# A change to a kernel

A Trainium2 kernel in raw Bass. Each change is traced through the code before it is run; then its result is given, and at the end why.

## The inputs

From the reference program:

~~~python
kernel_name = 'mk_decoder_preln_d1_seqx_r2_9893c3'
~~~

The reference program's inputs, by name, type and shape:

~~~text
x: float32 [8, 512, 512]
ctx_1024: float32 [8, 512, 512]
L0_attn_queries: float32 [4, 128, 512]
L0_attn_combiners: float32 [4, 512, 128]
L0_xattn_Wq: float32 [512, 512]
L0_xattn_bq: float32 [512]
L0_xattn_Wk: float32 [512, 512]
L0_xattn_bk: float32 [512]
L0_xattn_Wv: float32 [512, 512]
L0_xattn_bv: float32 [512]
L0_ffn_router_w: float32 [512, 16]
L0_ffn_router_b: float32 [16]
L0_ffn_w_gate: float32 [16, 512, 704]
L0_ffn_w_up: float32 [16, 512, 704]
L0_ffn_w_down: float32 [16, 704, 512]
L0_ffn_sw_gate: float32 [512, 704]
L0_ffn_sw_up: float32 [512, 704]
L0_ffn_sw_down: float32 [704, 512]
~~~

## The kernel

This version passes the check below. Parts that the changes do not touch are left out, as marked.

~~~python
from contextlib import ExitStack
import concourse.bass as bass
from concourse import mybir
F32 = mybir.dt.float32
F32R = mybir.dt.float32r
BF16 = mybir.dt.bfloat16
I32 = mybir.dt.int32
U32 = mybir.dt.uint32
ALU = mybir.AluOpType
ACT = mybir.ActivationFunctionType
AX_X = mybir.AxisListType.X
P = 128
B, S, D = 8, 512, 512
NT = S // P
NC = D // P
H = NC
N = B * S
E, K, F = 16, 2, 704
CAP = -(-5 * N * K // (4 * E))
ET = CAP // P
NSLOT = E * ET
FC = -(-F // P)
FH = F - (FC - 1) * P
GU = 2 * (FC - 1) + 1
WC = GU + FC
PAD = CAP
EPS = 1e-5
SCALE = float(D) ** -0.5
BANKS = 8
ROWS = 98
XS = 3
def three_pass(pe, out, parts, between=()):
    last = None
    todo = []
    for lh, ll, rh, rl in parts:
        todo += [(lh, rh), (lh, rl), (ll, rh)]
    for i, (left, right) in enumerate(todo):
        last = pe.matmul(out, left, right, start=(i == 0), stop=(i == len(todo) - 1))
        if i % 3 == 2 and between:
            between.pop(0)()
    return last
def build(nc, a):
    Y = nc.dram_tensor("tokens_normed", (N + PAD, D), F32, kind="Internal").ap()
    with ExitStack() as ctx:
        def sb(name, shape, dt):
            return ctx.enter_context(nc.sbuf_tensor(name, shape, dt))
        base, _ = nc.bump_sbuf(ROWS * D * 4)
        placed = []
        def at(row, shape, dt=F32):
            placed.append(row)
            return nc.alloc_sbuf_tensor_at(f"buffer{len(placed)}", [P] + shape, dt, offset=base + int(row * D * 4))
        shared = {
# ... lines 53 to 55 left out
            "ps": [ctx.enter_context(nc.psum_tensor(f"ps{i}", [P, 512], F32)) for i in range(BANKS)],
# ... lines 57 to 59 left out
def phase1(nc, ctx, a, Y, shared, at):
# ... lines 61 to 63 left out
    def sb(name, shape, dt):
        return ctx.enter_context(nc.sbuf_tensor(name, shape, dt))
    def sem(name):
        return ctx.enter_context(nc.semaphore(name))
    BANK = {"Y1T": (0, 1, 2, 3), "V": (4, 5, 6, 7), "Y2T": (0, 1, 2, 3), "L": (0,), "Q": (4, 5, 6, 7),
# ... lines 69 to 71 left out
    LAST_BANK = {"Y2T": (5, 6, 7, 4), "L": (4,), "X": (5,), "Z": (4,)}
    def bank_of(step, b, i=0):
        return ps[(LAST_BANK if b == B - 1 and step in LAST_BANK else BANK)[step][i]]
    s_mm = {k: ctx.enter_context(nc.semaphore(f"s_mm_{k}")) for k in BANK}
    s_ev = {k: ctx.enter_context(nc.semaphore(f"s_ev_{k}")) for k in BANK}
    def filled(eng, step, b, i=0):
        eng.wait_ge(s_mm[step], len(BANK[step]) * b + i + 1)
    def drained(eng, step, b, i=0):
        if 0 <= b < B:
            eng.wait_ge(s_ev[step], len(BANK[step]) * b + i + 1)
    WH, WL = at(22, [NC, D], F32R), at(26, [NC, D], F32R)
    VWH, VWL = at(30, [NC, D], F32R), at(34, [NC, D], F32R)
    QT = at(0, [H, H, P])
    CT = at(4, [H, H * P])
# ... lines 86 to 90 left out
    before = sb("before", [P, P], BF16)
# ... lines 92 to 100 left out
    G = at(12, [H * P])
    M = at(13, [H * P])
# ... lines 103 to 141 left out
    s_bkb, s_init, s_wh, s_whi = sem("s_bkb"), sem("s_init"), sem("s_wh"), sem("s_whi")
# ... lines 143 to 152 left out
    s_zero, s_pad = sem("s_zero"), sem("s_pad")
    s_dve = sem("s_dve")
    s_count, s_cnt = sem("s_count"), sem("s_cnt")
    def sync(sp):
        def load_x(b):
            if b >= XS:
                sp.wait_ge(s_out, 16 * (b - XS + 1))
            sp.dma_start(x[b % XS][:], a["x"][b].rearrange("(t p) d -> p t d", p=P)).then_inc(s_x[b % XS], 16)
        load_x(0)
        for dst, src in ((bias_col[:, 0:NC], a["bq"].rearrange("(c p) -> p c", p=P)),
                         (bias_col[:, NC:2 * NC], a["bk"].rearrange("(c p) -> p c", p=P)),
                         (bv_all[:], a["bv"].partition_broadcast(P)),
                         (rb_all[:], a["rb"].partition_broadcast(P)),
                         (rw[:], a["rw"].rearrange("(c p) e -> p c e", p=P))):
            with nc.allow_non_contiguous_dma(reason="a few columns of biases"):
                sp.dma_start(dst, src).then_inc(s_small, 16)
        sp.dma_start(prob[:], a["WqT"].rearrange("(c p) n -> p c n", p=P)).then_inc(s_wraw[0], 16)
        sp.dma_start(wk_raw[:], a["WkT"].rearrange("(c p) n -> p c n", p=P)).then_inc(s_wraw[1], 16)
        sp.dma_start(y2[:], a["Wv"].rearrange("(c p) n -> p c n", p=P)).then_inc(s_wraw[2], 16)
        sp.dma_start(CT[:], a["CT"]).then_inc(s_w, 16)
        sp.dma_start(QT[:], a["QT"]).then_inc(s_w, 16)
        load_x(1)
        load_x(2)
        def step(name, b):
            if name == "C":
                if b >= 1:
                    sp.wait_ge(s_cl, NC * b)
                sp.dma_start(craw[:], a["ctxT"][b].rearrange("(c p) k -> p c k", p=P)).then_inc(s_c, 16)
            if name == "PV":
                rows = slice(b * S, (b + 1) * S)
                sp.wait_ge(s_y2, NT * (b + 1))
                sp.wait_ge(s_yout, 16 * b)
                sp.dma_start(Y[rows, :].rearrange("(t p) d -> p t d", p=P), y2[:]).then_inc(s_yout, 16)
                sp.wait_ge(s_base, NT * (b + 1))
                sp.wait_ge(s_out, 16 * b)
                sp.dma_start(out[rows, :].rearrange("(t p) d -> p t d", p=P), x[b % XS][:]).then_inc(s_out, 16)
                if b + XS < B:
                    load_x(b + XS)
        return step
    def gpsimd(pool):
        n_pool = [0]
        def link(ins):
            n_pool[0] += 1
            ins.then_inc(s_pool, 1)
            pool.wait_ge(s_pool, n_pool[0])
        link(pool.memset(ident[:], 0.0))
        pool.affine_select(out=ident[:], in_=ident[:], compare_op=ALU.not_equal, fill=1.0, base=0,
                           pattern=[[-1, P]], channel_multiplier=1).then_inc(s_const, 1)
        link(pool.memset(before[:], 1.0))
        pool.affine_select(out=before[:], in_=before[:], compare_op=ALU.is_gt, fill=0.0, base=0,
                           pattern=[[1, P]], channel_multiplier=-1).then_inc(s_const, 1)
        pool.memset(ones[:], 1.0).then_inc(s_const, 1)
        pool.memset(count[:], 0.0).then_inc(s_const, 1)
        pool.memset(slot_list[:], 0.0).then_inc(s_const, 1)
        pool.memset(magic[:], 0x5F3759E0).then_inc(s_const, 1)
        pool.iota(iota_lo[:], [[1, P]], 0, 0, True).then_inc(s_const, 1)
        pool.iota(iota_e[:], [[1, E]], 0, 0, True).then_inc(s_const, 1)
        pool.iota(token_no[:], [[P, B * NT]], 0, 1, True).then_inc(s_const, 1)
        pool.iota(pad_no[:], [[0, E], [P, ET]], N, 1, True).then_inc(s_const, 1)
        pool.memset(vh[:, 0, :].bitcast(F32), 0.0).then_inc(s_zero, 1)
        pool.wait_ge(s_zero, 1)
        for dst in (Y, out):
            pool.dma_start(dst[N:N + PAD, :].rearrange("(t p) d -> p t d", p=P),
                           vh[:, 0, :].bitcast(F32).unsqueeze(1).to_broadcast([P, PAD // P, D])).then_inc(s_pad, 16)
        pool.wait_ge(s_pad, 32)
        def step(name, b):
            if name == "C":
                if b >= 1:
                    filled(pool, "SC", b - 1, NT - 1)
                for c in range(NC):
                    pool.wait_ge(s_ch, NC * b + c + 1)
                    pool.tensor_tensor(cl[:, c, :], craw[:, c, :], ch[:, c, :].bitcast(F32),
                                       ALU.subtract).then_inc(s_cl, 1)
            if name == "PV":
                for t in range(NT):
                    pool.wait_ge(s_y2, NT * b + t + 1)
                    pool.tensor_tensor(x[b % XS][:, t, :], x[b % XS][:, t, :], y2[:, t, :],
                                       ALU.add).then_inc(s_base, 1)
            if name == "LN1":
                for t in range(NT):
                    pool.wait_ge(s_y1, NT * b + t + 1)
                    pool.tensor_tensor(x[b % XS][:, t, :], x[b % XS][:, t, :], bv_all[:], ALU.add)\
                        .then_inc(s_xb, 1)
        return step
    def scalar(act):
        def copy(dst, src):
            return act.activation(dst, src, ACT.Copy)
        def normalise(k, dst, b, done):
            act.wait_ge(s_stat[k], b + 1)
            for t in range(NT):
                act.activation(dst[:, t, :], x[b % XS][:, t, :], ACT.Identity, bias=shift[k][:, t:t + 1],
                               scale=rstd[k][:, t:t + 1]).then_inc(done, 1)
        def normalise_x2(b):
            if b >= 1:
                act.wait_ge(s_yout, 16 * b)
                act.wait_ge(s_base, NT * b)
                filled(act, "Y2T", b - 1, NC - 1)
            normalise(2, y2, b, s_y2)
        def step(name, b):
# ... lines 252 to 256 left out
            if name == "T":
                for q in range(H):
                    filled(act, "T", b, q)
                    bank = bank_of("T", b, q)
                    copy(y[:, q, :], bank[:]).then_inc(s_ev["T"], 1)
            if name == "M":
                filled(act, "M", b)
                bank = bank_of("M", b, 0)
                copy(M[:], bank[:]).then_inc(s_ev["M"], 1)
            if name == "LN1":
                filled(act, "M", b)
# ... lines 268 to 270 left out
            if name == "INIT":
                act.wait_ge(s_wraw[2], 16)
                for c in range(NC):
                    copy(VWH[:, c, :], y2[:, c, :]).then_inc(s_wh, 1)
                for c in range(NC):
                    filled(act, "W", 0, c)
                    bank = bank_of("W", b, c)
                    copy(WH[:, c, :], bank[:]).then_inc(s_whi, 1)
            if name == "Y1T":
                for c in range(NC):
                    filled(act, "Y1T", b, c)
                    bank = bank_of("Y1T", b, c)
                    copy(y1h[:, c, :], bank[:]).then_inc(s_y1h, 1)
            if name == "Y2T":
                for c in range(NC):
                    filled(act, "Y2T", b, c)
                    bank = bank_of("Y2T", b, c)
                    copy(prob[:, c, :], bank[:]).then_inc(s_ev["Y2T"], 1)
            if name == "L":
                act.wait_ge(s_lg, b + 1)
# ... lines 291 to 299 left out
            if name == "G":
                filled(act, "G", b)
                bank = bank_of("G", b, 0)
                copy(G[:], bank[:]).then_inc(s_ev["G"], 1)
                for c in range(NC):
                    filled(act, "YT", b, c)
                    bank = bank_of("YT", b, c)
                    copy(yT[:, c, :], bank[:]).then_inc(s_ev["YT"], 1)
            if name == "SC":
                for t in range(NT):
# ... lines 310 to 314 left out
            if name == "PT":
                for c in range(NT):
                    filled(act, "PT", b, c)
                    bank = bank_of("PT", b, c)
                    copy(ph[:, c, :], bank[:]).then_inc(s_ph, 1)
            if name == "C":
                act.wait_ge(s_c, 16 * (b + 1))
                if b >= 1:
                    filled(act, "SC", b - 1, NT - 1)
                for c in range(NC):
                    copy(ch[:, c, :], craw[:, c, :]).then_inc(s_ch, 1)
            if name == "V":
                for t in range(NT):
                    filled(act, "V", b, t)
                    bank = bank_of("V", b, t)
                    copy(vh[:, t, :], bank[:]).then_inc(s_vh, 1)
                    if t == 1 and b >= 1:
                        normalise_x2(b - 1)
        return step
    def vector(dve):
        n_dve = [0]
        def link(ins):
            n_dve[0] += 1
            ins.then_inc(s_dve, 1)
            dve.wait_ge(s_dve, n_dve[0])
        def inverse_deviation(k):
            link(dve.tensor_scalar(veps[:], mv[:, :, 1], EPS, None, ALU.add))
            link(dve.tensor_scalar(rstd[k][:].bitcast(I32), veps[:].bitcast(I32), 1, -1,
                                   ALU.logical_shift_right, ALU.bitwise_xor))
            link(dve.tensor_tensor(rstd[k][:].bitcast(I32), rstd[k][:].bitcast(I32), magic[:], ALU.add))
            for _ in range(3):
                link(dve.tensor_tensor(rt[:], rstd[k][:], rstd[k][:], ALU.mult))
                link(dve.scalar_tensor_tensor(rt[:], rt[:], -0.5, veps[:], ALU.mult, ALU.mult))
                link(dve.scalar_tensor_tensor(rstd[k][:], rt[:], 1.5, rstd[k][:], ALU.add, ALU.mult))
        def deviations(k, b, used):
            src = x[b % XS]
            for t in range(NT):
                last = dve.bn_stats(stats[:, t, :], src[:, t, :])
            link(last)
            for t in range(NT):
                last = dve.bn_aggr(mv[:, t, :], stats[:, t, :])
            link(last)
            dve.wait_ge(used, NT * b)
            inverse_deviation(k)
            dve.scalar_tensor_tensor(shift[k][:], mv[:, :, 0], -1.0, rstd[k][:], ALU.mult, ALU.mult)\
                .then_inc(s_stat[k], 1)
# ... lines 361 to 365 left out
        def step(name, b):
            if name == "INIT":
                for c in range(NC):
                    dve.wait_ge(s_wh, c + 1)
                    last = dve.tensor_tensor(VWL[:, c, :], y2[:, c, :], VWH[:, c, :].bitcast(F32), ALU.subtract)
                last.then_inc(s_wh, 1)
                for c in range(NC):
                    dve.wait_ge(s_whi, c + 1)
                    filled(dve, "W", 0, c)
                    bank = bank_of("W", b, c)
                    dve.tensor_tensor(WL[:, c, :], bank[:], WH[:, c, :].bitcast(F32), ALU.subtract).then_inc(s_ev["W"], 1)
                filled(dve, "KR", 0)
                bank = bank_of("KR", b, 0)
# ... lines 379 to 394 left out
            if name == "V":
                for t in range(NT):
                    dve.wait_ge(s_vh, NT * b + t + 1)
                    bank = bank_of("V", b, t)
                    dve.tensor_tensor(vl[:, t, :], bank[:], vh[:, t, :].bitcast(F32), ALU.subtract)\
                        .then_inc(s_ev["V"], 1)
            if name == "KROW":
# ... lines 402 to 410 left out
            if name == "Y1T":
                for c in range(NC):
                    dve.wait_ge(s_y1h, NC * b + c + 1)
                    filled(dve, "Y1T", b, c)
                    bank = bank_of("Y1T", b, c)
                    dve.tensor_tensor(y1l[:, c, :], bank[:], y1h[:, c, :].bitcast(F32), ALU.subtract).then_inc(s_ev["Y1T"], 1)
            if name == "Q":
                for c in range(NC):
# ... lines 419 to 421 left out
                    dve.scalar_tensor_tensor(ql[:, c, :], bank[:], qbias[:, 2 * c:2 * c + 1],
                                                   qh[:, c, :].bitcast(F32), ALU.add, ALU.subtract).then_inc(s_ev["Q"], 1)
            if name == "SC":
                dve.wait_ge(s_krow, b + 1)
                for t in range(NT):
# ... lines 427 to 430 left out
                    dve.tensor_scalar(nbias[:, t:t + 1], mr[:, t:t + 1], krow[:, t:t + 1], -SCALE,
                                      ALU.subtract, ALU.mult).then_inc(s_nb, 1)
            if name == "PT":
                for c in range(NT):
                    dve.wait_ge(s_ph, NT * b + c + 1)
                    filled(dve, "PT", b, c)
                    bank = bank_of("PT", b, c)
                    dve.tensor_tensor(pl[:, c, :], bank[:], ph[:, c, :].bitcast(F32), ALU.subtract).then_inc(s_ev["PT"], 1)
            if name == "PV":
                drained(dve, "SC", b, NT - 1)
# ... lines 441 to 508 left out
            if name == "ONEHOT":
# ... lines 510 to 512 left out
                for n in range(K * NT):
                    k, t = divmod(n, NT)
                    hi = slot_hi[:, k, t:t + 1]
                    dve.tensor_scalar(oh_lo[n][:], iota_lo[:], slot_lo[:, k, t:t + 1], None,
                                      ALU.is_equal).then_inc(s_oh, 1)
                    dve.tensor_scalar(oh_hi[n][:, 0:NSLOT], iota_lo[:, 0:NSLOT], hi,
                                      idw[:, k, t:t + 1], ALU.is_equal, ALU.mult).then_inc(s_oh, 1)
                    dve.tensor_scalar(oh_hi[n][:, NSLOT:2 * NSLOT], iota_lo[:, 0:NSLOT], hi,
                                      gate[:, k, t:t + 1], ALU.is_equal, ALU.mult).then_inc(s_oh, 1)
            if name == "Z":
# ... lines 523 to 526 left out
                if b == B - 1:
                    dve.tensor_tensor(slot_index[:], slot_list[:, 0:NSLOT], pad_no[:], ALU.add)\
                        .then_inc(s_index, 1)
        return step
    def tensor(pe):
        def f32_group(out, pairs):
            for i, (left, right) in enumerate(pairs):
                last = pe.matmul(out, left, right, start=(i == 0), stop=(i == len(pairs) - 1))
            return last
        def transposes(step, b, src, c):
            for t in range(NT):
                last = pe.transpose(bank_of(step, b, c)[:, t * P:(t + 1) * P], src[:, t, c * P:(c + 1) * P],
                                    ident[:])
            last.then_inc(s_mm[step], 1)
        def logit_products(b):
            def product(t, c):
                ins = pe.matmul(bank_of("L", b)[:, t * E:(t + 1) * E], prob[:, c, t * P:(t + 1) * P], rw[:, c, :],
                                start=(c == 0), stop=(c == NC - 1))
                if (t, c) == (NT - 1, NC - 1):
                    ins.then_inc(s_mm["L"], 1)
            return [lambda t=t, c=c: product(t, c) for t in range(NT) for c in range(NC)]
        pe.wait_ge(s_const, 10)
        def step(name, b):
# ... lines 550 to 569 left out
            if name == "V":
                if b == 0:
                    pe.wait_ge(s_wh, NC + 1)
                pe.wait_ge(s_cl, NC * (b + 1))
                drained(pe, "PV", b - 1, 3)
                drained(pe, "A", b, 2)
                for t in range(NT):
                    if t == 1:
                        drained(pe, "Z", b - 2)
                    cols = slice(t * P, (t + 1) * P)
                    three_pass(pe, bank_of("V", b, t)[:], [(ch[:, c, cols], cl[:, c, cols], VWH[:, c, :], VWL[:, c, :])
                                                           for c in range(NC)]).then_inc(s_mm["V"], 1)
            if name == "Y1T":
# ... lines 583 to 587 left out
            if name == "Y2T":
                pe.wait_ge(s_y2, NT * (b + 1))
                for c in range(NC):
                    drained(pe, "Y1T", b + 1, c)
                    if b == B - 1 and c == 0:
                        drained(pe, "Z", b - 1)
                    transposes("Y2T", b, y2, c)
            if name == "Q":
                drained(pe, "Y1T", b, NC - 1)
                if b == 0:
                    drained(pe, "W", 0, NC - 1)
                    drained(pe, "QB", 0)
                logits = logit_products(b - 1) if b >= 1 else []
                for c in range(NC):
                    drained(pe, "V", b, c)
                    if c == 1 and b >= 1:
                        drained(pe, "Y2T", b - 1, NC - 1)
                    cols = slice(c * P, (c + 1) * P)
                    three_pass(pe, bank_of("Q", b, c)[:], [(WH[:, j, cols], WL[:, j, cols], y1h[:, j, :], y1l[:, j, :])
                                                           for j in range(NC)],
                               logits if c > 0 else []).then_inc(s_mm["Q"], 1)
                while logits:
                    logits.pop(0)()
            if name == "L" and b == B - 1:
                drained(pe, "Y2T", b, NC - 1)
                for product in logit_products(b):
                    product()
            if name == "G":
# ... lines 616 to 621 left out
                for q in range(H):
                    cols = slice(q * P, (q + 1) * P)
                    last = f32_group(bank_of("G", b)[:, cols], [(y[:, t, cols], y[:, t, cols]) for t in range(NT)])
                last.then_inc(s_mm["G"], 1)
                drained(pe, "Q", b - 1, 1)
# ... lines 627 to 637 left out
            if name == "SC":
                drained(pe, "Q", b, NC - 1)
                drained(pe, "YT", b + 1, 3)
                for t in range(NT):
                    cols = slice(t * P, (t + 1) * P)
                    three_pass(pe, bank_of("SC", b, t)[:], [(qh[:, c, cols], ql[:, c, cols], ch[:, c, :], cl[:, c, :])
                                                            for c in range(NC)]).then_inc(s_mm["SC"], 1)
            if name == "X":
# ... lines 646 to 652 left out
            if name == "M":
                drained(pe, "T", b, H - 1)
                for h in range(H):
                    cols = slice(h * P, (h + 1) * P)
                    last = f32_group(bank_of("M", b)[:, cols], [(QT[:, h, q, :], y[:, q, cols]) for q in range(H)])
                last.then_inc(s_mm["M"], 1)
            if name == "PT":
# ... lines 660 to 663 left out
            if name == "A":
# ... lines 665 to 668 left out
                for t in range(NT):
                    if t == NT - 1:
                        drained(pe, "PT", b - 1, 0)
                    for h in range(H):
                        cols = slice(h * P, (h + 1) * P)
                        last = pe.matmul(bank_of("A", b, t)[:, cols], yT[:, h, t * P:(t + 1) * P], M[:, cols],
                                         start=True, stop=True)
                    last.then_inc(s_mm["A"], 1)
            if name == "PV":
                drained(pe, "PT", b, NT - 1)
                for t in range(NT):
                    cols = slice(t * P, (t + 1) * P)
                    three_pass(pe, bank_of("PV", b, t)[:], [(ph[:, c, cols], pl[:, c, cols], vh[:, c, :], vl[:, c, :])
                                                            for c in range(NT)]).then_inc(s_mm["PV"], 1)
            if name == "Z":
# ... lines 684 to 688 left out
                last.then_inc(s_mm["Z"], 1)
        return step
    return {"sync": sync, "gpsimd": gpsimd, "scalar": scalar, "vector": vector, "tensor": tensor,
            "filled": filled, "drained": drained, "s_cl": s_cl, "s_krow": s_krow, "s_xb": s_xb, "s_base": s_base,
            "s_yout": s_yout, "s_out": s_out, "s_index": s_index}
def phase2(nc, ctx, a, Y, shared, at, attn):
    out = a["out"]
    ident, slot_list, slot_index = shared["ident"], shared["slot_list"], shared["slot_index"]
    filled, drained = attn["filled"], attn["drained"]
    RING = 22
    RAW = 6
    TMP = 3
    def sem(name):
        return ctx.enter_context(nc.semaphore(name))
    ps = shared["ps"]
    gate_bank = [ps[0], ps[2]]
    up_bank = [ps[1], ps[3]]
    down_bank = [ps[4], ps[5]]
    x_bank = [ps[6], ps[7]]
    wraw = [at(i, [D]) for i in range(RAW)]
    wh = [at(6 + 2 * i, [D], F32R) for i in range(RING)]
    wl = [at(7 + 2 * i, [D], F32R) for i in range(RING)]
    xn = [at(52, [ET, D]), at(84, [ET, D])]
    xh, xl = at(57, [NC, CAP], F32R), at(62, [NC, CAP], F32R)
    hh, hl = at(68, [FC, CAP], F32R), at(75.5, [FC, CAP], F32R)
    silu = [at(row, [512]) for row in (50, 67, 83)]
    ht = [at(row, [512]) for row in (96, 97, 51)]
    ost = at(89, [ET, D])
    s_zero, s_raw = sem("t_zero"), [sem(f"t_raw{i}") for i in range(RAW)]
    s_wh, s_wl = sem("t_wh"), sem("t_wl")
    s_xn = [sem("t_xn0"), sem("t_xn1")]
    s_xg = [sem("t_xg0"), sem("t_xg1")]
    s_xT, s_xh, s_xl = sem("t_xT"), sem("t_xh"), sem("t_xl")
    s_gu, s_silu, s_ht, s_hh, s_hl = sem("t_gu"), sem("t_silu"), sem("t_ht"), sem("t_hh"), sem("t_hl")
    s_down, s_ost = sem("t_down"), sem("t_ost")
    s_add = [sem(f"t_add{i}") for i in range(ET)]
    groups = [(0, g, NT, g == B - 1) for g in range(B)] + [(1 + e, e, ET, True) for e in range(E)]
    NG = len(groups)
    tiles_of = [tiles for _, _, tiles, _ in groups]
    tiles_before = [sum(tiles_of[:g]) for g in range(NG + 1)]
    def cuts(g):
        n = tiles_of[g] * P
        return [(0, n)] if n <= 512 else [(0, n // 2), (n // 2, n // 2)]
    units = [(g, c, j) for g in range(NG) for c in range(FC) for j in range(len(cuts(g)))]
    unit_no = {u: n for n, u in enumerate(units)}
    n_chunks = (1 + E) * WC
    FIRST = 14
    ahead = {"V": [("WEIGHTS", (0, 2))], "Q": [("WEIGHTS", (2, 6)), ("WEIGHTS", (6, 8))], "SC": [("LOAD", 0)],
             "PT": [("TOKENS", 0), ("WEIGHTS", (8, FIRST))]}
    order = []
    for i in range(-1, B):
# ... lines 740 to 747 left out
        for name, b in steps:
            if 0 <= b < (1 if name == "INIT" else B):
                order.append((name, b))
            if i == B - 1:
                order += ahead.get(name, [])
    router = {(0, 2): [("Y2T", B - 1)], (0, 3): [("L", B - 1)], (0, 5): [("X", B - 1)],
              (1, 1): [("ONEHOT", B - 1)], (1, 2): [("Z", B - 1)]}
    def ring_slot_free(eng, n):
        if n < 4:
            filled(eng, "A", B - 1, NT - 1)
        elif n < 6:
            eng.wait_ge(attn["s_cl"], NC * B)
        elif n < 8:
            eng.wait_ge(attn["s_out"], 16 * (B - 2))
        elif n < 16:
            filled(eng, "Q", B - 1, NC - 1)
        elif n < 18:
            filled(eng, "Y1T", B - 1, NC - 1)
            eng.wait_ge(attn["s_krow"], B)
        elif n < 20:
            filled(eng, "Z", B - 1)
        else:
            eng.wait_ge(attn["s_out"], 16 * (B - 1))
    def split_after(g, step):
        job, _, _, last = groups[g]
        if g == 0 and step in (0, 1, 2):
            return [FIRST + step]
        if g == 1 and step == 3:
            return list(range(FIRST + 3, RING))
        if not last:
            return []
        done = range(GU, WC) if step == "down" else range(2 * step, min(2 * step + 2, GU))
        return [job * WC + i + RING for i in done if job * WC + i + RING < n_chunks]
    def wait_last_use(eng, n):
        job, i = divmod(n, WC)
        g = B - 1 + job
        if i < GU:
            eng.wait_ge(s_gu, unit_no[(g, i // 2, len(cuts(g)) - 1)] + 1)
        else:
            eng.wait_ge(s_down, tiles_before[g + 1])
    def adds_of(g, t):
        return sum(tiles > t for tiles in tiles_of[:g])
    def rows_of(c):
        return P if c < FC - 1 else FH
    def tail(g):
        after = tiles_of[g + 1] if g + 1 < NG else 0
        for t in range(max(tiles_of[g], after)):
            if t < after:
                yield "x", g + 1, t
            if t < tiles_of[g]:
                yield "down", g, t
    def sync(sp):
        step = attn["sync"](sp)
        def load_tokens(g):
            if g >= 2:
                sp.wait_ge(s_xT, tiles_before[g - 1])
            sp.dma_start(xn[g % 2][:, 0:NT, :], Y[g * S:(g + 1) * S, :].rearrange("(t p) d -> p t d", p=P))\
              .then_inc(s_xn[g % 2], 16)
        def load_weights(n):
            if n >= RAW:
                sp.wait_ge(s_wl, n - RAW + 1)
            elif n == 0:
                filled(sp, "M", B - 1)
            job, i = divmod(n, WC)
            sp.dma_start(wraw[n % RAW][:], a["wts"][job, :, i * D:(i + 1) * D]).then_inc(s_raw[n % RAW], 16)
        for name, b in order:
            if name == "WEIGHTS":
                for n in range(*b):
                    load_weights(n)
            elif name == "LOAD":
                filled(sp, "SC", B - 1, NT - 1)
                sp.wait_ge(attn["s_yout"], 16)
                load_tokens(0)
            elif name != "TOKENS":
                step(name, b)
        for n in range(FIRST, RING):
            load_weights(n)
        sp.wait_ge(attn["s_yout"], 16 * B)
        sp.wait_ge(attn["s_base"], NT * B)
        filled(sp, "L", B - 1)
        for g in range(1, B):
            load_tokens(g)
        for n in range(RING, n_chunks):
            load_weights(n)
        sp.wait_ge(attn["s_out"], 16 * B)
    def gpsimd(pool):
        step = attn["gpsimd"](pool)
        def split(n):
            pool.wait_ge(s_wh, n + 1)
            pool.tensor_tensor(wl[n % RING][:], wraw[n % RAW][:], wh[n % RING][:].bitcast(F32),
                               ALU.subtract).then_inc(s_wl, 1)
        def slots(e, t):
            return bass.IndirectOffsetOnAxis(ap=slot_index[:, e * ET + t:e * ET + t + 1], axis=0)
        def gather(g):
            pool.wait_ge(s_xT, tiles_before[g - 1])
            for t in range(ET):
                pool.indirect_dma_start(xn[g % 2][:, t, :], None, Y[:, :], slots(groups[g][1], t),
                                        bounds_check=N + PAD - 1).then_inc(s_xg[g % 2], 16)
        for name, b in order:
            if name == "WEIGHTS":
                for n in range(*b):
                    split(n)
            elif name not in ("LOAD", "TOKENS"):
                step(name, b)
        for g, (job, part, tiles, last) in enumerate(groups):
            if g + 1 < NG and groups[g + 1][0] > 0:
                if g + 1 == B:
                    pool.wait_ge(attn["s_yout"], 16 * B)
                    pool.wait_ge(attn["s_index"], 1)
                gather(g + 1)
            for c in range(FC):
                for n in split_after(g, c):
                    split(n)
            for t in range(tiles):
                pool.wait_ge(s_ost, tiles_before[g] + t + 1)
                if job == 0:
                    pool.wait_ge(attn["s_out"], 16 * (part + 1))
                    pool.dma_start(out[part * S + t * P:part * S + (t + 1) * P, :], ost[:, t, :],
                                   accum_op=ALU.add).then_inc(s_add[t], 16)
                    continue
                if t == 0:
                    for i in range(ET):
                        pool.wait_ge(s_add[i], 16 * adds_of(g, i))
                pool.indirect_dma_start(out[:, :], slots(part, t), ost[:, t, :], None,
                                        bounds_check=N + PAD - 1, compute_op=ALU.add).then_inc(s_add[t], 16)
            for n in split_after(g, "down"):
                split(n)
        for i in range(ET):
            pool.wait_ge(s_add[i], 16 * adds_of(NG, i))
    def scalar(act):
        step = attn["scalar"](act)
        def copy(dst, src):
            return act.activation(dst, src, ACT.Copy)
        def split(n):
            act.wait_ge(s_raw[n % RAW], 16 * (n // RAW + 1))
            if n >= RING:
                wait_last_use(act, n - RING)
            else:
                ring_slot_free(act, n)
            copy(wh[n % RING][:], wraw[n % RAW][:]).then_inc(s_wh, 1)
        def x_hi(g, t):
            n = tiles_before[g] + t
            act.wait_ge(s_xT, n + 1)
            copy(xh[:, :, t * P:(t + 1) * P], x_bank[n % 2][:].rearrange("p (c n) -> p c n", c=NC))\
                .then_inc(s_xh, 1)
        def h_hi(u):
            g, c, j = units[u]
            first, n = cuts(g)[j]
            act.wait_ge(s_ht, u + 1)
            copy(hh[0:rows_of(c), c, first:first + n], ht[u % TMP][0:rows_of(c), 0:n]).then_inc(s_hh, 1)
        for name, b in order:
            if name == "WEIGHTS":
                for n in range(*b):
                    split(n)
            elif name == "TOKENS":
                for t in range(NT):
                    x_hi(0, t)
            elif name != "LOAD":
                step(name, b)
        act.wait_ge(attn["s_xb"], NT * B)
        for g in range(NG):
            for c in range(FC):
                for j, (first, n) in enumerate(cuts(g)):
                    u = unit_no[(g, c, j)]
                    if u >= TMP:
                        act.wait_ge(s_ht, u - TMP + 1)
                    act.wait_ge(s_gu, u + 1)
                    bank = gate_bank[u % 2] if c < FC - 1 else up_bank[u % 2]
                    act.activation(silu[u % TMP][0:rows_of(c), 0:n], bank[0:rows_of(c), 0:n], ACT.Silu)\
                       .then_inc(s_silu, 1)
                    if u > unit_no[(g, 0, 0)]:
# ... lines 919 to 924 left out
            h_hi(u)
            for m in split_after(g, FC - 1):
                split(m)
            for what, gx, t in tail(g):
                if what == "x":
                    x_hi(gx, t)
            for m in split_after(g, "down"):
                split(m)
    def vector(dve):
        step = attn["vector"](dve)
        def x_lo(g, t):
            n = tiles_before[g] + t
            dve.wait_ge(s_xh, n + 1)
            cols = slice(t * P, (t + 1) * P)
            dve.tensor_tensor(xl[:, :, cols], x_bank[n % 2][:].rearrange("p (c n) -> p c n", c=NC),
                              xh[:, :, cols].bitcast(F32), ALU.subtract).then_inc(s_xl, 1)
        def h_lo(u):
            g, c, j = units[u]
            first, n = cuts(g)[j]
            rows = rows_of(c)
            dve.wait_ge(s_hh, u + 1)
            dve.tensor_tensor(hl[0:rows, c, first:first + n], ht[u % TMP][0:rows, 0:n],
                              hh[0:rows, c, first:first + n].bitcast(F32), ALU.subtract).then_inc(s_hl, 1)
        for name, b in order:
            if name == "TOKENS":
                for t in range(NT):
                    x_lo(0, t)
            elif name not in ("LOAD", "WEIGHTS"):
                step(name, b)
        dve.memset(hh[FH:P, FC - 1, :].bitcast(F32), 0.0).then_inc(s_zero, 1)
        dve.memset(hl[FH:P, FC - 1, :].bitcast(F32), 0.0).then_inc(s_zero, 1)
        for g, (job, part, _, _) in enumerate(groups):
            for c in range(FC):
                for j, (first, n) in enumerate(cuts(g)):
                    u = unit_no[(g, c, j)]
                    if u >= TMP:
                        dve.wait_ge(s_hl, u - TMP + 1)
                    dve.wait_ge(s_silu, u + 1)
                    rows = slice(0, P) if c < FC - 1 else slice(FH, 2 * FH)
                    dve.tensor_tensor(ht[u % TMP][0:rows_of(c), 0:n], up_bank[u % 2][rows, 0:n],
                                      silu[u % TMP][0:rows_of(c), 0:n], ALU.mult).then_inc(s_ht, 1)
                    if u > unit_no[(g, 0, 0)]:
                        h_lo(u - 1)
                    for name, b in router.get((g, c), []):
                        step(name, b)
            h_lo(u)
            for what, gx, t in tail(g):
                if what == "x":
                    x_lo(gx, t)
                    continue
                n = tiles_before[g] + t
                dve.wait_ge(s_down, n + 1)
                if n == 0:
                    dve.wait_ge(attn["s_out"], 16 * B)
                if adds_of(g, t):
                    dve.wait_ge(s_add[t], 16 * adds_of(g, t))
                if job == 0:
                    dve.tensor_copy(ost[:, t, :], down_bank[n % 2][:]).then_inc(s_ost, 1)
                else:
                    gate = NSLOT + part * ET + t
                    dve.tensor_scalar(ost[:, t, :], down_bank[n % 2][:], slot_list[:, gate:gate + 1], None,
                                      ALU.mult).then_inc(s_ost, 1)
    def tensor(pe):
        step = attn["tensor"](pe)
        def transpose_tile(g, t):
            n = tiles_before[g] + t
            if t == 0 and groups[g][0] == 0:
                pe.wait_ge(s_xn[g % 2], 16 * (g // 2 + 1))
            if groups[g][0] > 0:
# ... lines 994 to 998 left out
            for c in range(NC):
                ins = pe.transpose(x_bank[n % 2][:, c * P:(c + 1) * P], xn[g % 2][:, t, c * P:(c + 1) * P],
                                   ident[:])
            ins.then_inc(s_xT, 1)
        for name, b in order:
            if name == "TOKENS":
                for t in range(NT):
                    transpose_tile(0, t)
            elif name not in ("LOAD", "WEIGHTS"):
                step(name, b)
        for g, (job, _, tiles, _) in enumerate(groups):
            base = job * WC
            pe.wait_ge(s_xl, tiles_before[g + 1])
            for c in range(FC):
                for j, (first, n) in enumerate(cuts(g)):
                    u = unit_no[(g, c, j)]
                    if u >= 2:
                        pe.wait_ge(s_ht, u - 1)
                    else:
                        drained(pe, "PV", B - 1, 2 * u)
                    cols = slice(first, first + n)
                    chunks = ([(gate_bank, 2 * c)] if c < FC - 1 else []) + [(up_bank, min(2 * c + 1, GU - 1))]
                    for bank, i in chunks:
                        m = base + i
                        pe.wait_ge(s_wl, m + 1)
                        ins = three_pass(pe, bank[u % 2][:, 0:n], [
                            (wh[m % RING][:, d * P:(d + 1) * P], wl[m % RING][:, d * P:(d + 1) * P],
                             xh[:, d, cols], xl[:, d, cols]) for d in range(NC)])
                    ins.then_inc(s_gu, 1)
                    if (g, c) == (1, 2):
                        pe.wait_ge(s_ost, 3)
                    for name, b in router.get((g, c), []):
                        step(name, b)
            for what, gx, t in tail(g):
                if what == "x":
                    transpose_tile(gx, t)
                    continue
                n = tiles_before[g] + t
                if n >= 2:
                    pe.wait_ge(s_ost, n - 1)
                if n == 0:
                    pe.wait_ge(s_zero, 2)
                if n == 1:
                    drained(pe, "X", B - 1)
                if n == NT:
                    drained(pe, "Z", B - 1)
                cols = slice(t * P, (t + 1) * P)
                for c in range(FC):
                    m = base + GU + c
                    if t == 0:
                        pe.wait_ge(s_wl, m + 1)
                        pe.wait_ge(s_hl, unit_no[(g, c, len(cuts(g)) - 1)] + 1)
                    for i, (left, right) in enumerate(((hh, wh), (hh, wl), (hl, wh))):
                        ins = pe.matmul(down_bank[n % 2][:], left[:, c, cols], right[m % RING][:],
                                        start=(c == 0 and i == 0), stop=(c == FC - 1 and i == 2))
                ins.then_inc(s_down, 1)
    block = ctx.enter_context(nc.Block())
    block.sync(sync)
    block.gpsimd(gpsimd)
    block.scalar(scalar)
    block.vector(vector)
    block.tensor(tensor)
def kernel(x, ctx_1024, L0_attn_queries, L0_attn_combiners, L0_xattn_Wq, L0_xattn_bq, L0_xattn_Wk, L0_xattn_bk,
           L0_xattn_Wv, L0_xattn_bv, L0_ffn_router_w, L0_ffn_router_b, L0_ffn_w_gate, L0_ffn_w_up, L0_ffn_w_down,
           L0_ffn_sw_gate, L0_ffn_sw_up, L0_ffn_sw_down):
    import numpy as np
    import concourse.bacc as bacc
    from concourse.bass_utils import run_bass_kernel_spmd
    def chunks(gate, up, down):
        j = gate.shape[0]
        full = (FC - 1) * P
        g = gate.reshape(j, NC, P, F)
        u = up.reshape(j, NC, P, F)
        pairs = np.stack([g[..., :full].reshape(j, NC, P, FC - 1, P), u[..., :full].reshape(j, NC, P, FC - 1, P)], 4)
        pairs = pairs.transpose(0, 2, 3, 4, 1, 5).reshape(j, P, (GU - 1) * D)
        mixed = np.concatenate([g[..., full:], u[..., full:]], 3).transpose(0, 2, 1, 3).reshape(j, P, D)
        d = np.pad(down, ((0, 0), (0, FC * P - F), (0, 0))).reshape(j, FC, P, D).transpose(0, 2, 1, 3)
        return np.concatenate([pairs, mixed, d.reshape(j, P, FC * D)], 2)
    q = np.asarray(L0_attn_queries).reshape(H, P, H, P)
    c = np.asarray(L0_attn_combiners).reshape(H, H, P, P)
    gate, up, down, sgate, sup, sdown = (np.asarray(w) for w in (
        L0_ffn_w_gate, L0_ffn_w_up, L0_ffn_w_down, L0_ffn_sw_gate, L0_ffn_sw_up, L0_ffn_sw_down))
    arrays = {
        "x": np.asarray(x),
        "ctxT": np.ascontiguousarray(np.asarray(ctx_1024).transpose(0, 2, 1)),
        "QT": np.ascontiguousarray(q.transpose(3, 0, 2, 1)),
        "CT": np.ascontiguousarray(c.transpose(2, 1, 0, 3)).reshape(P, H, H * P),
        "WqT": np.ascontiguousarray(np.asarray(L0_xattn_Wq).T),
        "WkT": np.ascontiguousarray(np.asarray(L0_xattn_Wk).T),
        "Wv": np.asarray(L0_xattn_Wv),
        "bq": np.asarray(L0_xattn_bq), "bk": np.asarray(L0_xattn_bk), "bv": np.asarray(L0_xattn_bv),
        "rw": np.asarray(L0_ffn_router_w), "rb": np.asarray(L0_ffn_router_b),
        "wts": np.concatenate([chunks(sgate[None], sup[None], sdown[None]), chunks(gate, up, down)], 0),
    }
    nc = bacc.Bacc("TRN2", target_bir_lowering=False, num_devices=1)
    args = {k: nc.dram_tensor(f"in_{k}", v.shape, F32, kind="ExternalInput").ap() for k, v in arrays.items()}
    args["out"] = nc.dram_tensor("out_tokens", (N + PAD, D), F32, kind="ExternalOutput").ap()
    build(nc, args)
    r = run_bass_kernel_spmd(nc, [{f"in_{k}": v for k, v in arrays.items()}], core_ids=[0])
    return r.results[0]["out_tokens"][:N].reshape(B, S, D)
~~~

## The check

Each version is built for the chip and then run in the instruction-level simulator with its race detector on. The run must end, and the outputs must be finite and agree with the reference within bounds. A version can fail by a data race, a semaphore race, a deadlock, NaN or inf, wrong values, a read of memory that it has not written, or a refusal by the build. The simulator fills memory that was never written with NaN and refuses most reads of bytes that still belong to an earlier tile. The race detector takes semaphore waits and drains, with what follows from them, as order. Queue order serves between TensorE's matmuls and transposes, except in the row-tile case below; on another engine it does not order a compute instruction's write after an earlier compute instruction's read, whatever the distance. It also counts as data races, when nothing orders them, two engines on one PSUM bank and 32-partition quadrant, reads included; two matmuls from different row tiles of one tiling mode into one bank and quadrant; and two Pool instructions in which different Q7 cores both read or both write the same 16 partitions, the cores being counted from each operand's start partition. A wait on an engine's compute instruction covers its earlier compute instructions. Most reads of SBUF or PSUM bytes last written under another tensor's name are refused, padding included.

## Change 1, to the kernel above

~~~diff
--- before.py
+++ after.py
@@ -714,7 +714,7 @@
     silu = [at(row, [512]) for row in (50, 67, 83)]
     ht = [at(row, [512]) for row in (96, 97, 51)]
     ost = at(89, [ET, D])
-    s_zero, s_raw = sem("t_zero"), [sem(f"t_raw{i}") for i in range(RAW)]
+    s_raw = [sem(f"t_raw{i}") for i in range(RAW)]
     s_wh, s_wl = sem("t_wh"), sem("t_wl")
     s_xn = [sem("t_xn0"), sem("t_xn1")]
     s_xg = [sem("t_xg0"), sem("t_xg1")]
@@ -834,8 +834,13 @@
         step = attn["gpsimd"](pool)
         def split(n):
             pool.wait_ge(s_wh, n + 1)
-            pool.tensor_tensor(wl[n % RING][:], wraw[n % RAW][:], wh[n % RING][:].bitcast(F32),
-                               ALU.subtract).then_inc(s_wl, 1)
+            hi, lo, rows = wh[n % RING], wl[n % RING], slice(0, P)
+            if n % WC == WC - 1:
+                hi, lo, rows = lo, hi, slice(FH, P)
+                pool.wait_ge(s_wl, n)
+            pool.tensor_tensor(lo[rows], wraw[n % RAW][rows], hi[rows].bitcast(F32), ALU.subtract).then_inc(s_wl, 1)
+            if n % WC == WC - 1:
+                pool.wait_ge(s_wl, n + 1)
         def slots(e, t):
             return bass.IndirectOffsetOnAxis(ap=slot_index[:, e * ET + t:e * ET + t + 1], axis=0)
         def gather(g):
@@ -884,7 +889,11 @@
                 wait_last_use(act, n - RING)
             else:
                 ring_slot_free(act, n)
-            copy(wh[n % RING][:], wraw[n % RAW][:]).then_inc(s_wh, 1)
+            if n % WC == WC - 1:
+                copy(wl[n % RING][FH:P], wraw[n % RAW][FH:P])
+                copy(wh[n % RING][0:FH], wraw[n % RAW][0:FH]).then_inc(s_wh, 1)
+            else:
+                copy(wh[n % RING][:], wraw[n % RAW][:]).then_inc(s_wh, 1)
         def x_hi(g, t):
             n = tiles_before[g] + t
             act.wait_ge(s_xT, n + 1)
@@ -894,6 +903,8 @@
             g, c, j = units[u]
             first, n = cuts(g)[j]
             act.wait_ge(s_ht, u + 1)
+            if c == FC - 1:
+                copy(hh[FH:P, c, first:first + n], ht[u % TMP][0:FH, 0:n])
             copy(hh[0:rows_of(c), c, first:first + n], ht[u % TMP][0:rows_of(c), 0:n]).then_inc(s_hh, 1)
         for name, b in order:
             if name == "WEIGHTS":
@@ -951,8 +962,6 @@
                     x_lo(0, t)
             elif name not in ("LOAD", "WEIGHTS"):
                 step(name, b)
-        dve.memset(hh[FH:P, FC - 1, :].bitcast(F32), 0.0).then_inc(s_zero, 1)
-        dve.memset(hl[FH:P, FC - 1, :].bitcast(F32), 0.0).then_inc(s_zero, 1)
         for g, (job, part, _, _) in enumerate(groups):
             for c in range(FC):
                 for j, (first, n) in enumerate(cuts(g)):
@@ -1036,8 +1045,6 @@
                 n = tiles_before[g] + t
                 if n >= 2:
                     pe.wait_ge(s_ost, n - 1)
-                if n == 0:
-                    pe.wait_ge(s_zero, 2)
                 if n == 1:
                     drained(pe, "X", B - 1)
                 if n == NT:
@@ -1048,9 +1055,11 @@
                     if t == 0:
                         pe.wait_ge(s_wl, m + 1)
                         pe.wait_ge(s_hl, unit_no[(g, c, len(cuts(g)) - 1)] + 1)
-                    for i, (left, right) in enumerate(((hh, wh), (hh, wl), (hl, wh))):
-                        ins = pe.matmul(down_bank[n % 2][:], left[:, c, cols], right[m % RING][:],
-                                        start=(c == 0 and i == 0), stop=(c == FC - 1 and i == 2))
+                    passes = [(hh, wh), (hh, wl), (hl, wh)] if c < FC - 1 else [(hh, wh), (hl, wh)]
+                    for i, (left, right) in enumerate(passes):
+                        rows = slice(0, FH) if c == FC - 1 and i == 1 else slice(0, P)
+                        ins = pe.matmul(down_bank[n % 2][:], left[rows, c, cols], right[m % RING][rows],
+                                        start=(c == 0 and i == 0), stop=(c == FC - 1 and i == 1))
                 ins.then_inc(s_down, 1)
     block = ctx.enter_context(nc.Block())
     block.sync(sync)
@@ -1072,7 +1081,7 @@
         pairs = np.stack([g[..., :full].reshape(j, NC, P, FC - 1, P), u[..., :full].reshape(j, NC, P, FC - 1, P)], 4)
         pairs = pairs.transpose(0, 2, 3, 4, 1, 5).reshape(j, P, (GU - 1) * D)
         mixed = np.concatenate([g[..., full:], u[..., full:]], 3).transpose(0, 2, 1, 3).reshape(j, P, D)
-        d = np.pad(down, ((0, 0), (0, FC * P - F), (0, 0))).reshape(j, FC, P, D).transpose(0, 2, 1, 3)
+        d = np.concatenate([down, down[:, F - FH:]], 1).reshape(j, FC, P, D).transpose(0, 2, 1, 3)
         return np.concatenate([pairs, mixed, d.reshape(j, P, FC * D)], 2)
     q = np.asarray(L0_attn_queries).reshape(H, P, H, P)
     c = np.asarray(L0_attn_combiners).reshape(H, H, P, P)
~~~

### Trace

1. The diff, hunk by hunk.
- Hunk 1: semaphore `s_zero` ("t_zero") of phase2 is dropped.
- Hunk 2: Pool `split`, for `n % WC == WC - 1`: writes `wh[FH:P]` from `wraw[FH:P]` and `wl[FH:P]`; new waits on `s_wl`.
- Hunk 3: ScalarE `split`, same chunks: copies into `wl[FH:P]` and `wh[0:FH]`; one `s_wh` increment.
- Hunk 4: `h_hi` adds a copy `ht[0:FH]` into `hh[FH:P, c]` for `c == FC - 1`.
- Hunk 5: the VectorE memsets of `hh[FH:P, 5]` and `hl[FH:P, 5]` go.
- Hunk 6: `pe.wait_ge(s_zero, 2)` goes.
- Hunk 7: last down chunk has two passes, the second on `rows` 0:FH; new `stop` condition; banks `ps[4]`, `ps[5]`.
- Hunk 8: the host pads `down` with a repeat of its last FH rows.

2. Constants. F = 704, FC = 6, FH = 64, GU = 11, WC = 17, CAP = 640, ET = 5, RING = 22, RAW = 6, n_chunks = 289. Special chunks: n = 16, 33, ..., 288, with i = 16 = GU + 5, the down chunk c = 5. Host rows: 704 + 64 = 768 = FC * P, so the reshape holds. In chunk 5, partitions 0:64 hold down rows 640:704 and partitions 64:128 hold them again.

3. Values. With W the 64 rows: ScalarE writes `wh[0:64]` = hi(W) and `wl[64:128]` = hi(W); Pool writes `wh[64:128]` = W - hi(W) = lo(W). `hh[0:64, 5]` and `hh[64:128, 5]` both hold hi(h). Pass 0 over 128 rows gives hh.Whi + hh.Wlo; pass 1 over rows 0:64 gives hl.Whi. These are the three terms of the old code. `start` stays on c = 0, i = 0; `stop` falls on c = 5, i = 1, the last matmul, which carries `s_down`.

4. Is any unwritten byte read? `wl[0:64]` of a special chunk is not written, and `wl` appears in no pass for c = 5. `hl[64:128, 5]` lost its memset; the only read at c = 5 is `left[rows, c, cols]` with rows 0:64, which `h_lo` writes under the name `hl`. `hh[64:128, 5]` is written per unit over `first:first + n`: 0:512 for shared groups (tiles 0..3), 0:320 and 320:640 for experts (tiles 0..4). Every column read is written. When a slot held a special chunk and next holds an ordinary one, both `wh` and `wl` are rewritten whole.

5. Operands. Start partitions are 0 or 64 with 64 partitions. Pool's three operands all start at 64. The ScalarE copy from partitions 0:64 to 64:128 takes each operand's partitions from dim 0 of its own access pattern, a shift of two whole quadrants; the Trainium skill does not say more on a shifted ScalarE copy, so a build refusal stays a small open risk.

6. ScalarE writes into `wl[n % RING]`, previously Pool's. For n = 33 (slot 11): `wait_last_use(act, 11)`, i = 11 ≥ GU, waits `s_down` ≥ `tiles_before[8]` = 32, after all PE reads of chunk 11 in `wh` and `wl`. Those reads followed `pe.wait_ge(s_wl, m + 1)`, so Pool's old write is ordered too. For n = 16 (slot 16): `ring_slot_free` waits on "Y1T" and `s_krow`, now directly on the writing engine. The first copy has no increment, but the second increments `s_wh`, and a wait on it covers the earlier copy. Pool's `wait_ge(s_wh, n + 1)` therefore orders its read of `wl[64:128]`. The two copies write different tensors. The reload of `wraw` waits `s_wl` ≥ n - RAW + 1, which follows both copies through Pool.

7. Pool neighbours. Operands starting at 64 use cores counted from that start, so partitions 64:80 fall to another core than in a full-width instruction. `pool.wait_ge(s_wl, n)` puts split n after split n - 1 and, by coverage, all earlier Pool instructions; `pool.wait_ge(s_wl, n + 1)` puts every later one after it. Both waits are on Pool's own increments, issued in order of n (0..13, 14..16 in g = 0, 17..21 in g = 1, then 22 on), so they are met: at n = 16, `s_wl` reaches 16 after split 15. `s_wh` and `s_wl` still get one increment per chunk.

8. The `hh[64:128, 5]` write against the previous group's down matmuls. `h_hi(u)` waits `s_ht` ≥ u + 1, which follows `s_silu`, which follows `s_gu` ≥ u + 1, a PE matmul of group g issued after the down matmuls of g - 1; the wait covers them. Against the earlier users of those bytes in phase 1: the new write has the same bytes per partition as `hh[0:64, 5]` and follows the same waits, among them `act.wait_ge(attn["s_xb"], NT * B)` and a `s_ht` increment from VectorE after its attention steps. The reader is ordered by `pe.wait_ge(s_hl, ...)`, `h_lo` waiting `s_hh` ≥ u + 1, incremented by the copy after it. The reuse of `ht[u % 3]` waits `s_hl` ≥ u - 2, same chain. Part of `scalar` around `h_hi(u - 1)` is left out.

9. The removed wait `s_zero` ≥ 2 ordered the first down matmul after VectorE's memsets and earlier VectorE work. At t = 0, `pe.wait_ge(s_hl, ...)` waits on a later VectorE instruction, which covers all of that. No name `s_zero` is left in phase2; phase1 has its own.

10. Row tiles in `down_bank`. The new 64-row matmul runs on row tile 0 of a 64-row mode and accumulates into the bank just written by a 128-row matmul. Is this a conflict? The Trainium skill, page "PSUM — Partial Sum Buffer", reports the collision for two TensorE writes from different row tiles of one tiling mode. The only 64-row matmul here always uses rows 0:64, the same tile; its neighbours are full-array matmuls of another mode, starting at row 0 too. The same page states that matmuls start and complete in program order, and the check takes queue order for such a pair. The written-bits are set by the `start` matmul over all 512 columns and four quadrants (M = 128), so pass 1 adds. The next tile goes to the other bank; tile n + 2 waits `s_ost` ≥ n + 1.

11. Deadlock. ScalarE and PE gain no waits; Pool's new waits depend only on its own instructions. At n = 288, Pool waits 288, then 289, the total count.

12. Weighing. No certain fault is found. The riskiest new accesses are the partial-partition Pool write into `wh[64:128]`, closed by `pool.wait_ge(s_wh, n + 1)` and the two `s_wl` waits, and the 64-row matmul into `down_bank`, closed by `rows = slice(0, FH)` keeping one row tile. Residual risks are a refusal of the shifted ScalarE copy and a bank conflict between tiling modes. The version is expected to pass.

Verdict before the run: it passes the check (chance of passing: 77 in 100).

### Result

The version failed with a data race.

~~~text
RaceCondition: Serialization hazard (Pool instruction with Q7 core 4 reading SBUF partitions 64-79 then Pool instruction with Q7 core 0 reading SBUF partitions 64-79): the earlier instruction completes at semaphore $201 >= 144 and engine Pool has only waited for $201 >= 128 when the current instruction issues; two Q7 cores both reading, or both writing, the same 16 SBUF partitions at the same time can corrupt data and hang the Pool engine (seen on trn2 hardware). Make the Pool engine wait for the earlier instruction's completion before it issues the current one.
Earlier instruction:
I-1294 :  PL DMACopy out=[dt.float32@out_tokens_set:[[512, 4736], [1, 512]]] in=[dt.float32@buffer99_147_set:[[2560, 128], [1, 512]], dt.uint32@slot_index_set:[[80, 128], [1, 1]], R[Pool_val_4735_1292]] queue=qPoolDynamic mode=Copy oob_is_err=True cce_op=AluOpType.add single_packet=False ant_dge_precooked=False  update:S[t_add0]+=16
Current instruction:
I-1313 :  PL TensorTensor wait:S[t_wl]>=50 out=[dt.float32r@buffer49_97_set+32768:[[512, 64], [1, 512]]] in=[dt.float32@buffer39_87_set+32768:[[512, 64], [1, 512]], dt.float32@buffer71_119_set+32768:[[512, 64], [1, 512]]] op=AluOpType.subtract  update:S[t_wl]++1
~~~

## Trying a fix

The earlier instruction is the t = 0 scatter of group 8: core 4 reads `slot_index` partitions 64-79 and `t_add0` reaches 144 (eight shared adds, 128, plus 16). Pool's last wait on it, before that scatter, is 128. The current one is `split(50)`: 50 % 17 = 16, so change 1 starts its operands at partition 64 and core 0 reads 64-79. It is the first chunk of `split_after(8, "down")`, straight after five scatters. The two `s_wl` waits order Pool's compute instructions, not these DMAs; step 7 overlooked them. The line at fault is `rows = slice(FH, P)` without such a wait. The repair must wait for all five `s_add` totals, in every expert group whose down list holds a special chunk, 50 to 288. Chunks 16 and 33 precede every scatter.

~~~diff
--- before.py
+++ after.py
@@ -877,4 +877,7 @@
                                         bounds_check=N + PAD - 1, compute_op=ALU.add).then_inc(s_add[t], 16)
             for n in split_after(g, "down"):
+                if job > 0 and n % WC == WC - 1:
+                    for i in range(ET):
+                        pool.wait_ge(s_add[i], 16 * adds_of(g + 1, i))
                 split(n)
         for i in range(ET):
~~~

`adds_of(g + 1, i)` counts group g's scatters: 144 for tiles 0 to 3 and 16 for tile 4 at g = 8. All five are issued already, so the waits can be met. The remaining risk is `gather(g + 1)`, which also reads `slot_index`: its wait likely sits in the left-out lines of `transpose_tile`, and reaches Pool through `s_down` and `s_wh`. Chunk 33 behind `gather(8)` raised no fault, which favours passing. Chance of passing: 88 in 100.

The patched version passed the check.

The run confirms that waiting for the five `s_add` totals closes the fault; the patched version was not run on a chip. The patch cures it and gives up the overlap of special splits 50 to 288 with their group's scatters. "core 4 reads `slot_index`" is a likely reading: the message does not say which operand. The forecast guessed at left-out lines for `gather(g + 1)`; no printed Pool wait covers it directly.

## Why change 1 failed

The rule comes from the check's text and the message: two different Q7 cores must not both read, or both write, the same 16 partitions unordered, cores being counted from each operand's start. Before the change the full-width split used the scatter's core on each partition, so no completion wait was needed. The message says that such an overlap can corrupt data and hang the Pool engine, as seen on trn2.

The trace in hindsight. Step 7 saw the shifted cores, then stated: "`pool.wait_ge(s_wl, n)` puts split n after split n - 1 and, by coverage, all earlier Pool instructions". It ran the wait only for n = 16, where split 15 directly precedes.

The printed group loop shows otherwise later. Since 11 + 22 = 33 and 33 % 17 = 16, every special chunk from 33 on stands first after a group's output DMAs. Those DMAs complete on `s_add[t]`, and the only Pool wait on it inside the loop was for earlier groups.

Step 12 repeated the error in "closed by `pool.wait_ge(s_wh, n + 1)` and the two `s_wl` waits". The residual risks it named, a refusal of the shifted ScalarE copy and a bank conflict between tiling modes, are not what the run reported, and the patched version passed with both left in place.

To carry over. When a change moves the start partition of a Pool operand, list the Pool instructions that may still be running beside it, indirect DMAs included, and find those that read or write the same 16 partitions with a different core. Each of these needs, where both instructions read or both write, a wait or an explicit drain that orders its completion, directly or through a chain of waits; a wait on the semaphore of a compute instruction does not by itself show that a DMA has completed.
